# A change to a kernel

A Trainium2 kernel in raw Bass. Each change is traced through the code before it is run; then its result is given, and at the end why.

## The inputs

The reference program's inputs, by name, type and shape:

~~~text
x: float32 [6250, 256]
src: int32 [100000]
dst: int32 [100000]
L0_gnn_Wq: float32 [256, 256]
L0_gnn_bq: float32 [256]
L0_gnn_Wk: float32 [256, 256]
L0_gnn_bk: float32 [256]
L0_gnn_Wv: float32 [256, 256]
L0_gnn_bv: float32 [256]
L0_gnn_Wo: float32 [256, 256]
L0_gnn_bo: float32 [256]
L0_gnn_W1: float32 [256, 512]
L0_gnn_b1: float32 [512]
L0_gnn_W2: float32 [512, 256]
L0_gnn_b2: float32 [256]
L0_gnn_bn1_g: float32 [256]
L0_gnn_bn1_b: float32 [256]
L0_gnn_bn2_g: float32 [256]
L0_gnn_bn2_b: float32 [256]
L1_gnn_w1: float32 [256, 512]
L1_gnn_b1: float32 [512]
L1_gnn_eps1: float32 []
L1_gnn_w2: float32 [512, 512]
L1_gnn_b2: float32 [512]
L1_gnn_eps2: float32 []
L1_gnn_w3: float32 [512, 256]
L1_gnn_b3: float32 [256]
L1_gnn_eps3: float32 []
~~~

## The kernel

This version passes the check below. Parts that the changes do not touch are left out, as marked.

~~~python
import concourse.bass as bass
from concourse import mybir
from contextlib import ExitStack
import itertools
from collections import namedtuple
F32 = mybir.dt.float32
F32R = mybir.dt.float32r
BF16 = mybir.dt.bfloat16
I32 = mybir.dt.int32
ALU = mybir.AluOpType
ACT = mybir.ActivationFunctionType
AX = mybir.AxisListType
N = 6250
E = 100000
D = 256
HEADS = 8
# ... lines 17 to 19 left out
P = 128
NB = 125
BLOCKS = N // NB
# ... lines 23 to 26 left out
T = 17
RE = T * P
TW = D + HEADS
EPP = 800
EP = E // EPP
REC = 4
# ... lines 33 to 72 left out
        self.engine, self.sem, self.n = engine, sem, 0
# ... lines 74 to 81 left out
def build(nc, x, src, dst, Wq, bq, Wk, bk, Wv, bv, Wo, bo, W1, b1, W2, b2, g1, be1, g2, be2,
          w1, c1, eps1, w2, c2, eps2, w3, c3, eps3, out):
    edges = nc.dram_tensor("edge_records", (E + RE, REC), I32).ap()
    table0 = nc.dram_tensor("table0", (N, TW), F32).ap()
    table1 = nc.dram_tensor("table1", (N, 2 * D), F32R).ap()
# ... lines 87 to 92 stand in the diff
    spare_rows = iter(range(16))
    with ExitStack() as ctx:
        def sb(name, shape, dt=F32):
            return ctx.enter_context(nc.sbuf_tensor(name, shape, dt))
        banks = [ctx.enter_context(nc.psum_tensor(f"bank{n}", [P, 512], F32)) for n in range(8)]
        columns = ctx.enter_context(ExitStack())
        arena = columns.enter_context(nc.sbuf_tensor("arena", [P, 2 * N], F32, side="right"))
        hT = arena[:, :].rearrange("p (k n) -> p k n", k=2)
        record = [sb(f"record{s}", [P, T, REC], I32) for s in range(2)]
        relative = [sb(f"relative{s}", [P, T]) for s in range(2)]
        identity = sb("identity", [P, P])
# ... lines 104 to 120 left out
        def early_sb(name, shape, dt=F32):
            return early.enter_context(nc.sbuf_tensor(name, shape, dt))
        identity_bf = early_sb("identity_bf", [P, P], BF16)
# ... lines 124 to 135 left out
        def phase_semaphores(phase, clear_later=False):
# ... lines 137 to 142 left out
            def sem(name):
                in_use.append(nc.alloc_semaphore(name))
                return in_use[-1]
            phase.callback(clear)
            return sem
        def first_store(engine, stored):
            n = next(spare_rows)
            engine.dma_start(spare[n:n + 1, :], identity[0:1, :]).then_inc(stored, 16)
        def block_rows(table, b):
            return table[bass.ds(b * NB, NB), :]
        Place = namedtuple("Place", "b s i dense t u")
        def place(b, j=0):
            return Place(j * 4 + b, b % 2, j * 2 + b // 2, None, b % 4, j + b // 4)
        def node_columns(k, b):
# ... lines 157 to 162 stand in the diff
            dst_loaded = sem("dst_loaded")
            src_loaded = sem("src_loaded")
            edge_memset = sem("edge_memset")
# ... lines 166 to 179 left out
            def piece(at, n):
                return arena[0:EP, at:at + n]
            dst_int = piece(0, EPP + 2).bitcast(I32)
            dst_f = piece(802, EPP + 2)
            compared = piece(4804, EPP)
            src_int = piece(5604, EPP).bitcast(I32)
            whole = piece(6404, EPP).bitcast(I32)
            pair_all = piece(7204, 2 * EPP).rearrange("p (e c) -> p e c", c=2)
            eps_f = arena[:, 8872:8875]
            pair_tail = arena[0:ROWS, 8876:8876 + 2 * ROW]
            def early_tile(name, shape, dt=F32):
                return phase.enter_context(nc.sbuf_tensor(name, shape, dt))
# ... lines 192 to 221 left out
            def _(sp):
                sp.wait_ge(edge_memset, 1)
                sp.dma_start(dst_int[:, 1:EPP + 1], dst.rearrange("(p e) -> p e", e=EPP)).then_inc(dst_loaded, 16)
                dst_rows = dst.rearrange("(p e) -> p e", e=EPP)
                with nc.allow_non_contiguous_dma("one neighbour per partition"):
                    sp.dma_start(dst_int[1:EP, 0:1], dst_rows[0:EP - 1, EPP - 1:EPP]).then_inc(dst_loaded, 16)
                    sp.dma_start(dst_int[0:EP - 1, EPP + 1:EPP + 2], dst_rows[1:EP, 0:1]).then_inc(dst_loaded, 16)
                sp.dma_start(src_int, src.rearrange("(p e) -> p e", e=EPP)).then_inc(src_loaded, 16)
                for n, w in enumerate((Wq, Wk, Wv)):
                    sp.dma_start(wqkv_sb[:, :, n * D:(n + 1) * D], w.rearrange("(k p) n -> p k n", p=P)).then_inc(loaded, 16)
                for n, b in enumerate((bq, bk, bv)):
                    sp.dma_start(bqkv_sb[:, n * D:(n + 1) * D], b.partition_broadcast(NB)).then_inc(loaded, 16)
# ... lines 234 to 237 left out
                sp.dma_start(pairs[E // ROW:E // ROW + ROWS, :], pair_tail).then_inc(pair_stored, 16)
# ... lines 239 to 241 left out
            def _(act):
                with nc.allow_non_contiguous_dma("vectors of one value per channel"):
# ... lines 244 to 247 left out
                    for n, e in enumerate((eps1, eps2, eps3)):
                        act.dma_start(eps_f[:, n:n + 1], e.partition_broadcast(P)).then_inc(made, 16)
                act.wait_ge(made, 16 * (len(loads) + 3))
            @block.gpsimd
            def _(pool):
                order = InOrder(pool, pool_order)
                order.step(pool.memset(identity[:, :], 0.0))
                pool.affine_select(out=identity[:, :], in_=identity[:, :], compare_op=ALU.not_equal, fill=1.0,
                                   base=0, pattern=[[-1, P]], channel_multiplier=1).then_inc(masks, 1)
                order.step(pool.memset(end_mask[:, :], 0.0))
                pool.affine_select(out=end_mask[:, :], in_=end_mask[:, :], compare_op=ALU.not_equal, fill=1.0,
                                   base=-(T - 1) - (P - 1), pattern=[[1, T]], channel_multiplier=1)
                pool.iota(column[:, :], pattern=[[1, P]], base=0, channel_multiplier=0,
                          allow_small_or_imprecise_dtypes=True).then_inc(masks, 1)
                pool.iota(minus_base[:, :], pattern=[[-NB, BLOCKS]], base=0, channel_multiplier=0,
                          allow_small_or_imprecise_dtypes=True).then_inc(masks, 1)
# ... lines 264 to 266 left out
                pool.iota(row_steps[:, :], pattern=[[1, ROWS]], base=0, channel_multiplier=0,
                          allow_small_or_imprecise_dtypes=True).then_inc(masks, 1)
                pool.memset(all_ones[:, :], 1.0).then_inc(masks, 1)
                pool.iota(node[:, 0:1], pattern=[[0, 1]], base=0, channel_multiplier=1,
                          allow_small_or_imprecise_dtypes=True).then_inc(masks, 1)
                pool.iota(member_row[:, :], pattern=[[1, PER_CHUNK], [0, GB]], base=0, channel_multiplier=0,
                          allow_small_or_imprecise_dtypes=True).then_inc(masks, 1)
                pool.iota(cut_at[:, :], pattern=[[CHUNK * GD, CHUNKS_G]], base=0, channel_multiplier=GD,
                          allow_small_or_imprecise_dtypes=True).then_inc(masks, 1)
                pool.iota(code_steps[:, :], pattern=[[CHUNK * CODES, CHUNKS_G]], base=0, channel_multiplier=CODES,
                          allow_small_or_imprecise_dtypes=True).then_inc(masks, 1)
                pool.iota(last_place[:, :], pattern=[[1, EP]], base=-(EP - 1), channel_multiplier=0,
                          allow_small_or_imprecise_dtypes=True).then_inc(masks, 1)
# ... lines 280 to 359 left out
            def _(pe):
                pe.wait_ge(masks, 13)
                pe.wait_ge(lasts_ready, 1)
                pe.matmul(banks[0][0:EP, 0:EP], all_ones[:, :], lasts[:, :], start=True, stop=True).then_inc(lasts_spread, 1)
# ... lines 364 to 370 left out
                pe.matmul(banks[4][0:EP, 0:CHUNKS_G], last_place[:, :], next_first[:, :], start=False, stop=True).then_inc(ends_shifted, 1)
# ... lines 372 to 377 left out
        with ExitStack() as phase:
# ... lines 379 to 386 left out
            records_stored, later_loaded = sem("d_records_stored"), sem("d_later_loaded")
            pause_done = sem("d_pause_done")
            def tile(name, shape, dt=F32):
                return phase.enter_context(nc.sbuf_tensor(f"d_{name}", shape, dt))
# ... lines 391 to 426 left out
            def _(pool):
                pool.iota(low_iota[:, :], pattern=[[1, P]], base=0, channel_multiplier=0,
                          allow_small_or_imprecise_dtypes=True).then_inc(made, 1)
                pool.iota(code_iota[:, :], pattern=[[1, CODES]], base=0, channel_multiplier=0,
                          allow_small_or_imprecise_dtypes=True).then_inc(made, 1)
# ... lines 432 to 446 left out
            @block.sync
            def _(sp):
                sp.dma_start(edges[0:E, :].rearrange("(p e) c -> p (e c)", e=EPP),
# ... lines 450 to 455 stand in the diff
                    sp.wait_ge(summed_read, read_counts((d + 1) * NH)[0])
# ... lines 457 to 463 stand in the diff
            @block.vector
            def _(dve):
                order = InOrder(dve, dve_order)
# ... lines 467 to 474 left out
                for c in range(CHUNKS_G):
                    dve.wait_ge(lists_copied, c + 1)
                    for at, (g, k) in enumerate(groups_of(c)):
# ... lines 478 to 491 left out
            def _(act):
                def copy_lists(c):
                    act.wait_ge(lists_turned, c + 1)
                    act.activation(lists[:, c, :, :].rearrange("p k g -> p (k g)"), banks[7][:, 0:2 * CHUNK], ACT.Copy).then_inc(lists_copied, 1)
                copy_lists(0)
                for d in range(DENSE):
                    if d >= 2:
                        act.wait_ge(stage_stored[d % 2], 16 * (d // 2))
                    for h, (g0, g1) in enumerate(HALVES):
# ... lines 501 to 503 left out
                        act.activation(*evict(d, h), ACT.Copy).then_inc(summed_read, 1)
# ... lines 505 to 531 left out
        with ExitStack() as phase:
            sem = phase_semaphores(phase, clear_later=True)
            def pair(name):
                return [sem(f"{name}{s}") for s in range(2)]
            def tiles(name, shape):
                return [phase.enter_context(nc.sbuf_tensor(f"{name}{s}", shape, F32)) for s in range(2)]
# ... lines 538 to 609 left out
            def _(act):
                for s in range(2):
                    act.sem_inc(hT_ready[s], 1)
                def deviation(k):
                    act.wait_ge(var_ready[k.s], k.i + 1)
                    act.activation(std[k.s][:, :], two[k.s][:, 1:2], ACT.Sqrt, bias=eps_ln[0:NB, :]).then_inc(std_ready[k.s], 1)
                def keep_columns(k):
# ... lines 617 to 619 left out
                    act.activation(hTs[k.s][:, :, :].rearrange("p k n -> p (k n)"), t_ps[k.s][:, 0:2 * NB], ACT.Relu).then_inc(hTs_ready[k.s], 1)
                    for c in range(2):
                        last = act.activation(node_columns(c, k.b), t_ps[k.s][:, c * NB:(c + 1) * NB], ACT.Relu)
# ... lines 623 to 625 left out
            def _(pe):
                for s in range(2):
                    pe.sem_inc(norm_turned[s], 1)
                def turn(k):
                    pe.wait_ge(norm_ready[k.s], k.i + 1)
                    pe.wait_ge(hT_ready[k.s], k.i + 1)
                    for c in range(2):
                        last = pe.transpose(t_ps[k.s][:, c * NB:(c + 1) * NB], norm[k.s][:, c * P:(c + 1) * P], identity[0:NB, 0:NB])
# ... lines 634 to 642 left out
        with ExitStack() as phase:
            sem = phase_semaphores(phase, clear_later=True)
            def pair(name):
                return [sem(f"a_{name}{s}") for s in range(2)]
            def tiles(name, shape, dt=F32):
# ... lines 648 to 654 stand in the diff
                                                                 pair("max_selected"))
            node_ready, first_spread, last_spread = pair("node_ready"), pair("first_spread"), pair("last_spread")
            shifted_ready, weights_ready = pair("shifted_ready"), pair("weights_ready")
# ... lines 658 to 666 left out
            onehot_bf, onehotT = tiles("onehot_bf", [P, T, P], BF16), tiles("onehotT", [NB, T, P], BF16)
            last_flag, reset, data = tiles("last_flag", [P, T]), tiles("reset", [P, HEADS, T]), tiles("data", [P, HEADS, T])
            local, bias = tiles("local", [P, HEADS, T]), tiles("bias", [P, HEADS])
# ... lines 670 to 677 left out
            pause = phase.enter_context(nc.sbuf_tensor("a_pause", [P, 1], F32))
            column_bf = phase.enter_context(nc.sbuf_tensor("column_bf", [P, P], BF16))
            selected = tiles("selected", [NB, HEADS + 1])
# ... lines 681 to 689 stand in the diff
            SPLIT = 512 // SPREAD
            HALVES = [(0, SPLIT), (SPLIT, T)]
            SELECT, FACTOR, CARRY = SPREAD * SPLIT, SPREAD * (T - SPLIT), SPREAD * (T - SPLIT) + HEADS * T
            MOST = 4 * BLOCKS
            block = phase.enter_context(nc.Block())
            def edge_range(engine, b):
                lo = engine.value_load(first_edge[0:1, bass.ds(b, 1)], min_val=0, max_val=E)
                hi = engine.value_load(first_edge[0:1, bass.ds(b + 1, 1)], min_val=0, max_val=E)
# ... lines 698 to 703 left out
            def count_of(engine, reg):
                return engine.snap(reg, min_val=0, max_val=MOST)
            def next_round(engine, reg):
                engine.reg_add(reg, reg, 1)
                return engine.snap(reg, min_val=1, max_val=MOST)
# ... lines 709 to 718 left out
            def in_order_of_use(engine, one_round):
# ... lines 720 to 722 left out
                def further(s, b):
                    lo, hi = edge_range(engine, b)
                    with engine.If(hi > lo + RE):
                        with engine.Fori(lo + RE, hi, RE) as at:
# ... lines 727 to 737 left out
            def _(sp):
                rounds = counters(sp, "sp_rounds")
                def load_records(s, at):
# ... lines 741 to 746 stand in the diff
            def _(pool):
                rounds = counters(pool, "pool_rounds")
                def gather(s, beside=None):
                    found = None
                    before = count_of(pool, rounds[s])
                    wait_apart(pool, record_loaded[s], before * 16 + 16, 16)
                    wait_apart(pool, quarters_used[s], before * NQ + 1, 1)
                    for q, (j0, j1) in enumerate(QUARTERS):
                        for j in range(j0, j1):
# ... lines 756 to 761 left out
                            if j == j1 - 1 and q < NQ - 1:
                                wait_apart(pool, quarters_used[s], before * NQ + q + 2, 1)
                            if j == QUARTERS[0][1] and beside is not None:
# ... lines 765 to 768 left out
                    next_round(pool, rounds[s])
                    return found
                def further(s, found):
                    lo, hi = found
# ... lines 773 to 778 stand in the diff
                    further(1, gather(0, lambda: edge_range(pool, 2 * i + 1)))
                further(0, gather(1, lambda: edge_range(pool, BLOCKS - 2)))
                further(1, edge_range(pool, BLOCKS - 1))
            @block.vector
            def _(dve):
# ... lines 784 to 794 left out
                order.step(dve.tensor_copy(identity_bf[:, :], identity[:, :]))
# ... lines 796 to 810 left out
                def prepare_small(s, b):
# ... lines 812 to 818 left out
                    dve.sem_inc(bias_ready[s], 1)
                def prepare_onehot(s):
                    for j in range(T):
                        last = dve.tensor_scalar(onehot_bf[s][:, j, :], column_bf[:, :], relative[s][:, j:j + 1], None, ALU.is_equal)
                    last.then_inc(onehot_ready[s], 1)
# ... lines 824 to 826 left out
                def scores_of(s):
                    r = count_of(dve, rounds[s])
                    rows = gathered0[s].rearrange("p (j c) -> p j c", c=TW)
                    dve.wait_ge(prepared[s], r)
# ... lines 831 to 834 left out
                def scan_partitions(s, r):
                    dve.wait_ge(tops_turned[s], r)
                    dve.wait_ge(bias_copied[s], r)
# ... lines 838 to 898 left out
                def attend(s):
                    dve.wait_ge(quarters_used[s], count_of(dve, rounds[s]) * NQ + NQ)
# ... lines 901 to 944 left out
                def more_rounds(s, i):
                    b = 2 * i + s
                    lo, hi = edge_range(dve, b)
                    with dve.If(hi > lo + RE):
                        with dve.Fori(lo + RE, hi, RE) as at:
# ... lines 950 to 952 left out
                            order.step(dve.tensor_tensor(acc[s][:, :], acc[s][:, :], acc_ps[s][0:NB, 0:TW], ALU.add))
                            prepare_small(s, b)
                            prepare_onehot(s)
                            next_round(dve, rounds[s])
# ... lines 957 to 968 left out
                next_round(dve, rounds[0])
# ... lines 970 to 975 left out
                residual(1, PAIRS - 1)
                order.restart()
            @block.scalar
# ... lines 979 to 984 stand in the diff
                    act.dma_start(self_row[s][:, :], table0[bass.ds(b * NB, NB), 0:D]).then_inc(self_loaded[s], 16)
# ... lines 986 to 1006 stand in the diff
                    r = count_of(act, rounds[s])
                    rows = gathered0[s].rearrange("p (j c) -> p j c", c=TW)
                    act.wait_ge(shifted_ready[s], r)
                    if joined:
                        act.activation(rescale[s][:, :], rescale[s][:, :], ACT.Exp)
                    act.activation(node_ps[1][:, FACTOR:FACTOR + T * HEADS].rearrange("p (j h) -> p j h", h=HEADS), alpha2[s][:, :, :],
                                   ACT.Exp).then_inc(weights_ready[s], 1)
                    act.activation(rows[:, :, D:TW], alpha2[s][:, :, :], ACT.Exp).then_inc(sums_weighed[s], 1)
                    act.activation(run_m[s][:, :], node_m[s][:, :], ACT.Copy)
# ... lines 1016 to 1018 left out
                def copy_attended(s, i):
                    act.wait_ge(att_turned[s], i + 1)
                    act.activation(attT[s][:, :, :].rearrange("p k n -> p (k n)"), mix_ps[s][:, 256:256 + 2 * NB],
                                   ACT.Copy).then_inc(att_copied[s], 1)
                def first_round(s, i, before, done, after):
                    if before is not None:
# ... lines 1025 to 1031 stand in the diff
                    if after is not None:
                        widen(after[0])
                def more_rounds(s, i):
# ... lines 1035 to 1044 stand in the diff
                copy_attended(1, PAIRS - 1)
            @block.tensor
            def _(pe):
                rounds = counters(pe, "pe_rounds")
                for s in range(2):
                    pe.sem_inc(quarters_used[s], NQ)
                def sums(s, i, q):
                    r = count_of(pe, rounds[s])
# ... lines 1053 to 1056 left out
                        pe.wait_ge(sums_weighed[s], r)
                        pe.wait_ge(block_done[s], i + 1)
                    j0, j1 = QUARTERS[q]
                    for j in range(j0, j1):
# ... lines 1061 to 1080 stand in the diff
                def turn_carries(s, r):
# ... lines 1082 to 1088 stand in the diff
                                         start=(j == 0), stop=(j == T - 1))
# ... lines 1090 to 1095 stand in the diff
                        for j in range(j0, j1):
                            last = pe.matmul(half[:, (j - j0) * SPREAD:(j - j0 + 1) * SPREAD], onehotT[s][:, j, :], parts,
                                             start=True, stop=True)
                        last.then_inc(spread[s], 1)
                def turn_attended(s, i):
                    pe.wait_ge(attended[s], i + 1)
                    for k in range(2):
                        last = pe.transpose(mix_ps[s][:, 256 + k * NB:256 + (k + 1) * NB], self_row[s][:, k * P:(k + 1) * P],
                                            identity[0:NB, 0:NB])
                    last.then_inc(att_turned[s], 1)
                def project(s, i):
                    pe.wait_ge(att_copied[s], i + 1)
                    for m in range(2):
                        for k in range(2):
# ... lines 1110 to 1116 stand in the diff
                    turn_carries(s, r)
                    if before is not None:
                        sums(before[0], before[1], 2)
                    select_maxima(s, r)
# ... lines 1121 to 1130 stand in the diff
                        next_round(pe, rounds[after[0]])
                    sums(s, i, 0)
                    if before is not None:
                        project(*before)
                    sums(s, i, 1)
                def more_rounds(s, i):
                    lo, hi = edge_range(pe, 2 * i + s)
                    with pe.If(hi > lo + RE):
# ... lines 1139 to 1152 stand in the diff
                sums(1, PAIRS - 1, 3)
                turn_attended(1, PAIRS - 1)
                project(1, PAIRS - 1)
# ... lines 1156 to 1164 left out
        with ExitStack() as phase:
            sem = phase_semaphores(phase, clear_later=True)
            def pair(name):
                return [sem(f"f_{name}{s}") for s in range(2)]
# ... lines 1169 to 1172 left out
            hidden = [phase.enter_context(nc.sbuf_tensor(f"hidden{s}", [P, 4, NU], F32)) for s in range(2)]
            up_ps, down_ps = [banks[0:2], banks[2:4]], banks[4:6]
            block = phase.enter_context(nc.Block())
            def unit_columns(k, u):
                return hT[:, k, bass.ds(u * NU, NU)]
# ... lines 1178 to 1212 left out
            def _(act):
                act.wait_ge(variance_ready, 1)
                act.activation(spread[:, :], moments[:, :, 1], ACT.Sqrt, bias=eps_bn[:, :]).then_inc(spread_ready, 1)
                def rectify(s, i):
                    act.wait_ge(up_ready[s], i + 1)
                    for m in range(4):
                        act.activation(hidden[s][:, m, :], up_ps[s][m // 2][:, (m % 2) * NU:(m % 2 + 1) * NU], ACT.Relu,
                                       bias=b1T[:, m:m + 1]).then_inc(hidden_ready[s], 1)
# ... lines 1221 to 1251 left out
        with ExitStack() as phase:
            sem = phase_semaphores(phase)
            def pair(name):
                return [sem(f"g_{name}{s}") for s in range(2)]
            def tiles(name, shape, count=2):
                return [phase.enter_context(nc.sbuf_tensor(f"g_{name}{s}", shape, F32)) for s in range(count)]
# ... lines 1258 to 1292 left out
            def _(act):
# ... lines 1294 to 1298 left out
                act.activation(spread[:, :], moments[:, :, 1], ACT.Sqrt, bias=eps_bn[:, :]).then_inc(spread_ready, 1)
                act.wait_ge(affine_ready, 1)
                def affine(k):
                    act.wait_ge(turned[k.s], k.i + 1)
                    for m in range(2):
                        last = act.activation(yT[k.s][:, m, :], node_columns(m, k.b), ACT.Identity, bias=shift[:, m:m + 1],
                                              scale=gain[:, m:m + 1])
                    last.then_inc(normed[k.s], 1)
                def keep_x1(k):
# ... lines 1308 to 1311 left out
                    act.activation(x1_sb[k.t][:, :], y_ps[k.s][0:NB, 0:D], ACT.Copy).then_inc(x1_ready[k.s], 1)
                def deviation(k):
                    act.wait_ge(stats_ready[k.s], k.i + 1)
                    act.wait_ge(centred[k.s], k.i + 1)
                    act.activation(std[k.s][:, :], two[k.s][:, 1:2], ACT.Sqrt, bias=eps_ln[0:NB, :]).then_inc(std_ready[k.s], 1)
                def rectify(k):
                    act.wait_ge(centred[k.s], k.i + 2)
                    act.wait_ge(lower_ready[k.s], k.i + 1)
                    act.activation(h_sb[k.s][:, :], norm[k.s][:, :], ACT.Relu).then_inc(h_ready[k.s], 1)
                def keep_upper(k):
                    act.wait_ge(upper_cut[k.s], k.i + 1)
                    act.activation(rows_first[:, bass.ds(k.b, 1), 0:D].rearrange("p o c -> p (o c)"), upper[k.s][:, :],
                                   ACT.Copy).then_inc(upper_ready[k.s], 1)
# ... lines 1325 to 1371 left out
            def _(pool):
# ... lines 1373 to 1377 left out
                def store_rows(k):
                    wait_apart(pool, upper_ready[k.s], k.i + 2, 2)
                    wait_apart(pool, lower_ready[k.s], k.i + 2, 2)
                    pool.dma_start(block_rows(table1, k.b), rows_first[:, bass.ds(k.b, 1), :].rearrange("p o c -> p (o c)")).then_inc(rows_stored, 16)
# ... lines 1382 to 1386 left out
        def mixed_layer(n, table):
# ... lines 1388 to 1392 left out
            with ExitStack() as phase:
                sem = phase_semaphores(phase, clear_later=(n == 0))
                def pair(name):
                    return [sem(f"l{n}_{name}{s}") for s in range(2)]
                def tiles(name, shape, dt=F32, count=2):
                    return [phase.enter_context(nc.sbuf_tensor(f"l{n}_{name}{s}", shape, dt)) for s in range(count)]
                QUARTERS = [(0, 4), (4, 8), (8, 12), (12, T)]
# ... lines 1400 to 1408 left out
                onehot_ready, sums_ready, sums_read, z_ready = (pair("onehot_ready"), pair("sums_ready"), pair("sums_read"),
# ... lines 1410 to 1438 left out
                sum_ps, turn_ps, product_ps, hidden_ps = banks[0:2], banks[2:4], banks[4:6], banks[6:8]
# ... lines 1440 to 1474 left out
                def count_of(engine, reg):
                    return engine.snap(reg, min_val=0, max_val=4 * BLOCKS)
# ... lines 1477 to 1479 left out
                def _(sp):
                    rounds, few = counters(sp, "sp_r"), counters(sp, "sp_f")
                    def load_weights():
                        if last_layer:
                            sp.dma_start(c3_sb[:, :], c3.partition_broadcast(NB)).then_inc(weights_loaded, 16)
# ... lines 1485 to 1487 left out
                    def load_few(k):
# ... lines 1489 to 1491 left out
                        with sp.Fori(lo, hi, OV) as at:
                            sp.wait_ge(few_used[k.t], few_of(sp, few[k.t]) + 1)
                            sp.dma_start(few_record[k.t][:, :], edges[bass.ds(at, OV), :]).then_inc(few_loaded[k.t], 16)
                            sp.reg_add(few[k.t], few[k.t], 1)
                    def load_records(k):
# ... lines 1497 to 1499 left out
                        with sp.Fori(lo, hi, RE) as at:
                            sp.wait_ge(round_gathered[k.t], count_of(sp, rounds[k.t]) + 1)
                            sp.dma_start(record[k.t][:, :, :].rearrange("p j c -> p (j c)"),
                                         edges[bass.ds(at, RE), :].rearrange("(p j) c -> p (j c)", j=T)).then_inc(record_loaded[k.t], 16)
# ... lines 1504 to 1516 left out
                def _(pool):
# ... lines 1518 to 1532 left out
                    def gather(k):
# ... lines 1534 to 1536 left out
                        with pool.Fori(lo, hi, RE) as at:
                            g = buffer_of(k)
                            wait_apart(pool, record_loaded[k.t], count_of(pool, rounds[k.t]) * 16 + 16, 16)
# ... lines 1540 to 1553 left out
                def _(dve):
# ... lines 1555 to 1574 left out
                    def onehots(k):
# ... lines 1576 to 1579 left out
                        with dve.Fori(lo, hi, RE) as at:
# ... lines 1581 to 1585 left out
                            dve.wait_ge(quarters_used[g], count_of(dve, seen[k.t]) * NQ + NQ)
# ... lines 1587 to 1589 left out
                            last.then_inc(onehot_ready[k.t], 1)
# ... lines 1591 to 1630 left out
                def _(act):
# ... lines 1632 to 1636 left out
                    def load_part(k, c, later=0):
# ... lines 1638 to 1640 left out
                        act.dma_start(packed[r][:, 0:h1 - h0, :].rearrange("p h n -> p (h n)"),
                                      adjacency[bass.ds(k.b + later, 1), :, h0 * NB:h1 * NB].rearrange("o p x -> (o p) x")).then_inc(part_loaded[r], 16)
                    def cast_part(u, c):
# ... lines 1644 to 1646 left out
                        act.activation(part[r][:, 0:h1 - h0, :].rearrange("p h n -> p (h n)"),
                                       packed[r][:, 0:h1 - h0, :].rearrange("p h n -> p (h n)"), ACT.Copy).then_inc(part_cast[r], 1)
# ... lines 1649 to 1661 left out
                    def copy_turned(k):
                        act.wait_ge(sum_turned[k.s], k.i + 2)
                        act.activation(zT[k.s][:, :, :].rearrange("p k n -> p (k n)"), turn_ps[k.s][:, 0:k_tiles * NB],
                                       ACT.Copy).then_inc(zT_ready[k.s], 1)
                    def rectify(k):
                        act.wait_ge(hidden_product[k.s], k.i + 1)
                        for m in range(4):
                            act.activation(hiddenT[k.s][:, m, :], hidden_ps[k.s][:, m * NB:(m + 1) * NB], ACT.Relu,
                                           bias=c1T[:, m:m + 1]).then_inc(hidden_ready[k.s], 1)
                    def store(k):
                        s = k.s
                        if not last_layer:
                            act.wait_ge(product[s], k.i + 1)
                            act.wait_ge(stored[s], (k.i + 1) * 16)
                            act.activation(result[s][:, :], product_ps[s][0:NB, 0:width], ACT.Copy).then_inc(result_ready[s], 1)
# ... lines 1677 to 1688 left out
                def _(pe):
# ... lines 1690 to 1702 left out
                    def sums(k):
# ... lines 1704 to 1721 left out
                        else:
                            pe.matmul(total, zeros[:, 0:NB], zeros[:, 0:row_width], start=True, stop=True)
                            with pe.Fori(lo, hi, RE) as at:
                                g = buffer_of(k)
                                pe.wait_ge(onehot_ready[k.t], count_of(pe, rounds[k.t]) + 1)
                                before = count_of(pe, emptied[g])
                                for q, (j0, j1) in enumerate(QUARTERS):
                                    pe.wait_ge(rows_gathered[g][q], (before + 1) * (16 * (j1 - j0)))
# ... lines 1730 to 1762 left out
        def wide_layer(n, table, w):
            k_tiles = w // P
            with ExitStack() as phase:
                sem = phase_semaphores(phase)
                def pair(name):
                    return [sem(f"l{n}_{name}{s}") for s in range(2)]
                def tiles(name, shape):
                    return [phase.enter_context(nc.sbuf_tensor(f"l{n}_{name}{s}", shape, F32)) for s in range(2)]
                QUARTERS = [(0, 4), (4, 8), (8, 12), (12, T)]
# ... lines 1772 to 1775 left out
                onehot_ready, sums_ready, sums_read, z_ready = (pair("onehot_ready"), pair("sums_ready"), pair("sums_read"),
# ... lines 1777 to 1803 left out
                sum_ps, turn_ps, product_ps, tabled_ps = banks[0:2], banks[2], banks[3], banks[4:8]
# ... lines 1805 to 1859 left out
                def count_of(engine, reg):
                    return engine.snap(reg, min_val=0, max_val=4 * BLOCKS)
                @block.sync
                def _(sp):
                    rounds = counters(sp, "sp_r")
                    few = counter(sp, "sp_f")
                    def load_few(lo, hi):
                        with sp.Fori(lo, hi, OV) as at:
                            sp.wait_ge(few_used, few_of(sp, few) + 1)
                            sp.dma_start(few_record[:, :], edges[bass.ds(at, OV), :]).then_inc(few_loaded, 16)
                            sp.reg_add(few, few, 1)
                    def load_block(s, i):
# ... lines 1872 to 1874 left out
                        else:
                            t = record_of(s, i)
                            with sp.Fori(lo, hi, RE) as at:
                                sp.wait_ge(round_gathered[t], count_of(sp, rounds[t]) + 1)
                                sp.dma_start(record[t][:, :, :].rearrange("p j c -> p (j c)"),
                                             edges[bass.ds(at, RE), :].rearrange("(p j) c -> p (j c)", j=T)).then_inc(record_loaded[t], 16)
# ... lines 1881 to 1885 left out
                def _(pool):
# ... lines 1887 to 1906 left out
                    def gather(s, i):
# ... lines 1908 to 1913 left out
                        with pool.Fori(lo, hi, RE) as at:
                            wait_apart(pool, record_loaded[t], count_of(pool, rounds[t]) * 16 + 16, 16)
# ... lines 1916 to 2145 left out
~~~

## The check

Each version is built for the chip and then run in the instruction-level simulator with its race detector on. The run must end, and the outputs must be finite and agree with the reference within bounds. A version can fail by a data race, a semaphore race, a deadlock, NaN or inf, wrong values, a read of memory that it has not written, or a refusal by the build. The simulator fills memory that was never written with NaN and refuses most reads of bytes that still belong to an earlier tile.

## Change 1, to the kernel above

~~~diff
--- before.py
+++ after.py
@@ -87,6 +87,7 @@
     table2 = nc.dram_tensor("table2", (N, HID), F32).ap()
     table3 = nc.dram_tensor("table3", (N, D), F32).ap()
     x1 = nc.dram_tensor("x1", (N, D), F32).ap()
+    dst_list = nc.dram_tensor("dst_list", (E + RE,), F32).ap()
     pairs = nc.dram_tensor("pair_records", (E // ROW + ROWS, 2 * ROW), F32).ap()
     adjacency = nc.dram_tensor("adjacency", (BLOCKS, P, BLOCKS * NB), BF16).ap()
     spare = nc.dram_tensor("spare", (16, P), F32).ap()
@@ -157,6 +158,7 @@
             return hT[:, k, bass.ds(b * NB, NB)]
         record_all = arena[0:EP, 1604:1604 + EPP * REC].rearrange("p (e c) -> p e c", c=REC)
         tail = arena[:, 8804:8804 + T * REC].rearrange("p (e c) -> p e c", c=REC)
+        dst_all = arena[0:EP, 803:803 + EPP]
         with ExitStack() as phase:
             sem = phase_semaphores(phase, clear_later=True)
             loaded = sem("weights_loaded")
@@ -450,6 +452,9 @@
                              record_all.bitcast(I32).rearrange("p e c -> p (e c)")).then_inc(records_stored, 16)
                 sp.dma_start(edges[E:E + RE, :].rearrange("(p e) c -> p (e c)", e=T),
                              tail.bitcast(I32).rearrange("p e c -> p (e c)")).then_inc(records_stored, 16)
+                sp.dma_start(dst_list[0:E].rearrange("(p e) -> p e", e=EPP), dst_all).then_inc(records_stored, 16)
+                with nc.allow_non_contiguous_dma("the nodes of the edges behind the last one"):
+                    sp.dma_start(dst_list[E:E + RE].rearrange("(p e) -> p e", e=T), tail[:, :, 1]).then_inc(records_stored, 16)
                 for tile, w in ((wo_sb, Wo), (wf1_sb, W1), (wf2_sb, W2)):
                     sp.dma_start(tile[:, :, :], w.rearrange("(k p) n -> p k n", p=P)).then_inc(later_loaded, 16)
                 for d, b in enumerate(BUILT):
@@ -457,7 +462,7 @@
                     if d >= POOL_FROM:
                         sp.wait_ge(summed_taken, read_counts((d + 1) * NH)[1])
                     sp.dma_start(adjacency[b, :, :], stage[d % 2][:, :, :].rearrange("p h n -> p (h n)")).then_inc(stage_stored[d % 2], 16)
-                sp.wait_ge(records_stored, 32)
+                sp.wait_ge(records_stored, 64)
                 sp.wait_ge(later_loaded, 48)
                 sp.wait_ge(stage_stored[0], 16 * (DENSE - DENSE // 2))
                 sp.wait_ge(stage_stored[1], 16 * (DENSE // 2))
@@ -648,7 +653,8 @@
                 return [phase.enter_context(nc.sbuf_tensor(f"a_{name}{s}", shape, dt)) for s in range(2)]
             record_loaded, rows_gathered, quarters_used = pair("record_loaded"), pair("rows_gathered"), pair("quarters_used")
             onehot_wide = pair("onehot_wide")
-            onehot_ready, T_ready, T_copied, prepared = pair("onehot_ready"), pair("T_ready"), pair("T_copied"), pair("prepared")
+            onehot_ready, wide_loaded, apart_ready, prepared = pair("onehot_ready"), pair("wide_loaded"), pair("apart_ready"), pair("prepared")
+            nodes_made = sem("a_nodes_made")
             bias_ready, bias_turned, bias_copied = pair("bias_ready"), pair("bias_turned"), pair("bias_copied")
             scan1_ready, tops_turned = pair("scan1_ready"), pair("tops_turned")
             scan_ready, carry_ready, ends_ready, max_selected = (pair("scan_ready"), pair("carry_ready"), pair("ends_ready"),
@@ -681,9 +687,10 @@
             self_alpha = phase.enter_context(nc.sbuf_tensor("self_alpha", [NB, BLOCKS, HEADS], F32))
             score_parts = phase.enter_context(nc.sbuf_tensor("score_parts", [NB, BLOCKS, 3, HEADS], BF16))
             score_rest = phase.enter_context(nc.sbuf_tensor("score_rest", [NB, BLOCKS, HEADS], F32))
-            turn_ps, acc_ps, mix_ps, node_ps = banks[0:2], banks[2:4], banks[4:6], banks[6:8]
+            dst_wide, apart = tiles("dst_wide", [NB, RE]), tiles("apart", [NB, RE], BF16)
+            minus_node = phase.enter_context(nc.sbuf_tensor("a_minus_node", [NB, BLOCKS], F32))
+            acc_ps, mix_ps, node_ps = banks[2:4], banks[4:6], banks[6:8]
             spread_sum = phase.enter_context(nc.sbuf_tensor("a_spread_sum", [P, T, 2 * HEADS], F32))
-            CHUNKS = [(c, min(c + 4, T)) for c in range(0, T, 4)]
             QUARTERS = [(0, 4), (4, 8), (8, 12), (12, T)]
             NQ = len(QUARTERS)
             SPREAD = 3 * 2 * HEADS
@@ -741,6 +748,8 @@
                     sp.wait_ge(ends_ready[s], count_of(sp, rounds[s]) + 1)
                     sp.dma_start(record[s][:, :, :].rearrange("p j c -> p (j c)"),
                                  edges[bass.ds(at, RE), :].rearrange("(p j) c -> p (j c)", j=T)).then_inc(record_loaded[s], 16)
+                    sp.wait_ge(apart_ready[s], count_of(sp, rounds[s]) + 1)
+                    sp.dma_start(dst_wide[s][:, :], dst_list[bass.ds(at, RE)].partition_broadcast(NB)).then_inc(wide_loaded[s], 16)
                     next_round(sp, rounds[s])
                 in_order_of_use(sp, load_records)
             @block.gpsimd
@@ -773,6 +782,8 @@
                     with pool.If(hi > lo + RE):
                         with pool.Fori(lo + RE, hi, RE):
                             gather(s)
+                pool.iota(minus_node[:, :], pattern=[[-NB, BLOCKS]], base=0, channel_multiplier=-1,
+                          allow_small_or_imprecise_dtypes=True).then_inc(nodes_made, 1)
                 gather(0)
                 with pool.Fori(0, PAIRS - 1) as i:
                     further(0, gather(1, lambda: edge_range(pool, 2 * i)))
@@ -979,6 +990,9 @@
             def _(act):
                 rounds = counters(act, "act_rounds")
                 act.wait_ge(tables_ready, 1)
+                act.wait_ge(nodes_made, 1)
+                for s in range(2):
+                    act.sem_inc(apart_ready[s], 1)
                 def begin_block(s, i):
                     b = 2 * i + s
                     act.wait_ge(block_done[s], i + 1)
@@ -986,21 +1000,22 @@
                     act.activation(run_max[s][:, :], scores[:, bass.ds(b, 1), :].rearrange("p o h -> p (o h)"), ACT.Copy)
                     act.activation(node_parts[s][:, :, 0:HEADS], score_parts[:, bass.ds(b, 1), :, :].rearrange("p o k h -> p (o k) h"),
                                    ACT.Copy).then_inc(block_begun[s], 1)
-                def prepare(s):
+                def prepare(s, b):
                     before = count_of(act, rounds[s])
                     rec = record[s][:, :, :].bitcast(F32)
                     act.wait_ge(bias_ready[s], before + 1)
                     act.activation(reset[s][:, :, 1:T], rec[:, 1:T, 2].unsqueeze(1).broadcast_to([P, HEADS, T - 1]), ACT.Copy)
                     act.wait_ge(bias_turned[s], before + 1)
                     act.activation(biasT[s][:, :], mix_ps[s][0:HEADS, P:2 * P], ACT.Copy).then_inc(bias_copied[s], 1)
-                    for c, (j0, j1) in enumerate(CHUNKS):
-                        act.wait_ge(T_ready[s], before * len(CHUNKS) + c + 1)
-                        act.activation(onehotT[s][:, j0:j1, :].rearrange("p j e -> p (j e)"),
-                                       turn_ps[c % 2][0:NB, 0:(j1 - j0) * P], ACT.Copy).then_inc(
-                                           T_copied[s] if j1 < T else prepared[s], 1)
+                    act.wait_ge(wide_loaded[s], before * 16 + 16)
+                    act.activation(apart[s][:, :], dst_wide[s][:, :], ACT.Abs, bias=minus_node[:, bass.ds(b, 1)]).then_inc(apart_ready[s], 1)
+                    act.wait_ge(apart_ready[s], before + 2)
+                    act.activation(onehotT[s][:, :, :], apart[s][:, :].rearrange("n (p j) -> n j p", j=T), ACT.Relu,
+                                   bias=1.0, scale=-1.0).then_inc(prepared[s], 1)
                     next_round(act, rounds[s])
                 def widen(s):
                     r = count_of(act, rounds[s])
+                    act.wait_ge(onehot_ready[s], r)
                     act.wait_ge(quarters_used[s], r * NQ)
                     act.activation(onehot[s][:, :, :], onehot_bf[s][:, :, 0:NB], ACT.Copy).then_inc(onehot_wide[s], 1)
                 def weights(s, joined):
@@ -1025,7 +1040,7 @@
                         self_exp(*before)
                     begin_block(s, i)
                     if after is not None:
-                        prepare(after[0])
+                        prepare(after[0], 2 * after[1] + after[0])
                     weights(s, False)
                     if before is not None:
                         copy_attended(*before)
@@ -1035,10 +1050,10 @@
                     lo, hi = edge_range(act, 2 * i + s)
                     with act.If(hi > lo + RE):
                         with act.Fori(lo + RE, hi, RE) as at:
-                            prepare(s)
+                            prepare(s, 2 * i + s)
                             widen(s)
                             weights(s, True)
-                prepare(0)
+                prepare(0, 0)
                 widen(0)
                 over_blocks(act, first_round, more_rounds)
                 self_exp(1, PAIRS - 1)
@@ -1061,20 +1076,10 @@
                         last = pe.matmul(acc_ps[s][0:NB, 0:TW], onehot[s][:, j, :], rows[:, j, :], start=(j == 0), stop=(j == T - 1),
                                          skip_group_check=True)
                     last.then_inc(quarters_used[s], 1)
-                def prepare(s, chunks):
+                def prepare(s):
                     before = count_of(pe, rounds[s])
-                    if chunks[0] == 0:
-                        pe.wait_ge(bias_ready[s], before + 1)
-                        pe.transpose(mix_ps[s][0:HEADS, P:2 * P], bias[s][:, :], identity[:, :]).then_inc(bias_turned[s], 1)
-                        pe.wait_ge(onehot_ready[s], before + 1)
-                    for c in chunks:
-                        j0, j1 = CHUNKS[c]
-                        if c >= 2:
-                            pe.wait_ge(T_copied[s], before * (len(CHUNKS) - 1) + c - 1)
-                        for j in range(j0, j1):
-                            last = pe.matmul(turn_ps[c % 2][:, (j - j0) * P:(j - j0 + 1) * P], onehot_bf[s][:, j, :], identity_bf[:, :],
-                                             start=True, stop=True)
-                        last.then_inc(T_ready[s], 1)
+                    pe.wait_ge(bias_ready[s], before + 1)
+                    pe.transpose(mix_ps[s][0:HEADS, P:2 * P], bias[s][:, :], identity[:, :]).then_inc(bias_turned[s], 1)
                 def turn_tops(s, r):
                     pe.wait_ge(scan1_ready[s], r)
                     pe.transpose(mix_ps[s][0:HEADS, 0:P], local[s][:, :, T - 1], identity[:, :]).then_inc(tops_turned[s], 1)
@@ -1082,7 +1087,7 @@
                     wait_apart(pe, scan_ready[s], r, 1)
                     pe.transpose(node_ps[1][:, CARRY:CARRY + HEADS], scanned[s][:, 0:P], identity[0:HEADS, 0:HEADS]).then_inc(carry_ready[s], 1)
                 def select_maxima(s, r):
-                    pe.wait_ge(prepared[s], r)
+                    pe.wait_ge(onehot_ready[s], r)
                     pe.wait_ge(ends_ready[s], r + 1)
                     for j in range(T):
                         last = pe.matmul(node_ps[0][0:P, SELECT:SELECT + 3 * (HEADS + 1)], onehot_bf[s][:, j, :], ends_parts[s][:, :, j, :],
@@ -1090,6 +1095,7 @@
                     last.then_inc(max_selected[s], 1)
                 def spread_nodes(s, r):
                     pe.wait_ge(block_begun[s], 1)
+                    pe.wait_ge(prepared[s], r)
                     pe.wait_ge(node_ready[s], r)
                     parts = node_parts[s][:, :, :].rearrange("p k c -> p (k c)")
                     for half, (j0, j1), spread in zip(node_ps, HALVES, (first_spread, last_spread)):
@@ -1110,7 +1116,6 @@
                             last = pe.matmul(acc_ps[s][:, m * NB:(m + 1) * NB], wo_sb[:, k, m * P:(m + 1) * P], attT[s][:, k, :],
                                              start=(k == 0), stop=(k == 1))
                     last.then_inc(projected[s], 1)
-                every = range(len(CHUNKS))
                 def first_round(s, i, before, done, after):
                     r = count_of(pe, rounds[s])
                     turn_tops(s, r)
@@ -1121,10 +1126,8 @@
                     if before is not None:
                         sums(before[0], before[1], 3)
                     if after is not None:
-                        prepare(after[0], every[0:2])
+                        prepare(after[0])
                     spread_nodes(s, r)
-                    if after is not None:
-                        prepare(after[0], every[2:])
                     if before is not None:
                         turn_attended(*before)
                     if after is not None:
@@ -1139,14 +1142,14 @@
                         with pe.Fori(lo + RE, hi, RE) as at:
                             sums(s, i, 2)
                             sums(s, i, 3)
-                            prepare(s, every)
+                            prepare(s)
                             next_round(pe, rounds[s])
                             r = count_of(pe, rounds[s])
                             for step in (turn_tops, turn_carries, select_maxima, spread_nodes):
                                 step(s, r)
                             sums(s, i, 0)
                             sums(s, i, 1)
-                prepare(0, every)
+                prepare(0)
                 next_round(pe, rounds[0])
                 over_blocks(pe, first_round, more_rounds)
                 sums(1, PAIRS - 1, 2)
~~~

### Trace

1. Hunks in order.
- DRAM `dst_list` (E+RE, F32) is added, with view `dst_all` = arena[0:125, 803:1603].
- Phase d: two more stores on `records_stored`; its final wait goes from 32 to 64.
- Attention semaphores: `T_ready`/`T_copied` become `wide_loaded`/`apart_ready`; `nodes_made` is new.
- Tiles `dst_wide`, `apart`, `minus_node` are added; `turn_ps` (banks 0 and 1) and `CHUNKS` go.
- SP loads `dst_wide`; Pool makes `minus_node`.
- ACT builds `onehotT` by Abs and Relu; `widen` gains a wait on `onehot_ready`; `prepare` gains `b`.
- PE `prepare` keeps only the bias transpose; `select_maxima` waits `onehot_ready`; `spread_nodes` waits `prepared`; the second half of `prepare` before `turn_attended` disappears.

2. Stores. `dst_f = piece(802, 802)` spans 802..1603, so columns 803..1602 are the 800 owned edges without the two neighbours, and `record_all` starts at 1604. The early DVE lines that fill `dst_f` and the tail are left out. Four stores of 16 give 64, matching the full wait. Largest `at` is below E, so `at + RE` stays below E+RE. The broadcast reads 2176 floats per partition, and the strided tail store has 2176 short runs in all, below the 65,535-per-engine limit. In bounds.

3. Arithmetic. `minus_node[n,b]` = -125b - n from the iota with base 0. Abs gives |dst - 125b - n|; for block 3, node 4, dst 379 it is 0, dst 380 gives 1. BF16 holds 0 and 1 exactly, and every larger integer rounds to at least 2. Relu(1 - x) gives 1 only for 0. Edge `p*17+j` lands at `onehotT[n,j,p]` by `"n (p j) -> n j p"`, matching the record layout. Neighbouring blocks' edges give 0. Values agree with the old transpose. An ACTIVATE may take immediate or per-partition scale and bias, per the Trainium skill's ScalarE page.

4. Does `dst_wide` get overwritten early? ACT sets `apart_ready` to 1 once. SP waits count+1: trip 0 needs 1, trip 1 needs 2 (after Abs 0), trip n needs n+1. ACT waits `wide_loaded` 16, 32, ..., 16n+16; only one load per slot is in flight, so each full count is one load's. Between Abs and Relu stands `apart_ready >= before + 2`, which is 2 on trip 0 and n+2 on trip n: exactly Abs n. The read after write is fenced.

5. Can startup lock? Pool's iota precedes `gather(0)` and waits on nothing printed. SP issues the record load before its wait for `apart_ready`. On later trips `ends_ready` already needs the earlier round's scores, which need `prepared`, behind Abs. No cycle in the printed waits.

6. `onehotT` overwritten while PE still reads? Relu n follows ACT's wait `bias_turned >= before + 1`. PE issues that transpose after `spread_nodes` of the same slot's previous round, and matmuls complete in program order per the TensorE page. Ordered. `spread_nodes` now waits `prepared[s], r` before reading, so the producer is covered too. `select_maxima` reads `onehot_bf`, and `onehot_ready >= r` is attached to DVE's last write. `widen` takes the same wait with r after `next_round`: 1 on the first trip. Correct counts.

7. Removed waits. PE's old second call `prepare(after[0], every[2:])` held `pe.wait_ge(T_copied[s], ...)` for chunks 2, 3 and 4. ACT issues `biasT` before the first chunk copy, on a strict FIFO, so that wait also put PE behind ACT's read of `mix_ps[s][0:HEADS, P:2 * P]`. Straight after it came `turn_attended(*before)`. What takes its place?

8. Take a middle trip with s = 1: `before` and `after` both lie on slot 0. PE now runs: bias transpose into `mix_ps[0][0:8,128:256]` with `bias_turned[0]`; `spread_nodes(1, r)`; then `turn_attended` writing `mix_ps[0]` columns 256..505. ACT, after `bias_turned[0]`, reads columns 128..255 of the same bank, partitions 0..7. Both touch quadrant 0 of bank 4, and PE's write comes while nothing printed has confirmed ACT's read.

9. Could `spread_nodes(1)` order it? It waits `block_begun[1]` (ACT, issued before `prepare`), `prepared[1]` (the other slot, a trip earlier) and `node_ready[1]`. None of these follows the `biasT` read for slot 0. `bias_copied[0]` is waited on by DVE in `scan_partitions(0, r)`, for the new round.

10. Could `attended[0]` order it? DVE's `attend` waits `quarters_used[s]` for `rounds*NQ + NQ`, which holds only before `next_round` of the new slot-0 round; otherwise it would ask for sums PE issues later. `scores_of` and `scan_partitions` of the new round use the count after `next_round`, so their waits on `prepared[0]` and `bias_copied[0]` fall after `attend` begins. The lines that increment `attended` (901-944) are left out, so a later signal cannot be excluded, but no printed wait gives the order. PE's `project` waits `att_copied` only afterwards.

11. Does disjoint column space save it? The Trainium skill's PSUM page says that different engines touching one bank and quadrant at once collide even on disjoint columns, and that the guard belongs to the bank. ACT can also be late, since `reset` precedes its `bias_turned` wait. In `more_rounds` the case is different: `turn_tops` waits `scan1_ready`, behind DVE's wait on `prepared`, which closes it there.

12. Remaining places. New tiles add 2*8704 + 2*4352 + 200 = 26312 bytes per partition; the total cannot be formed from the printed lines. `scores_of` waits `prepared`, now on Relu, still behind the `reset` and `biasT` activations on the FIFO.

13. Weighing. Data, counts and the new buffers hold. The remaining fault is the lost `T_copied` order between ACT's `biasT` read and PE's `turn_attended` write in one `mix_ps` bank. The forecast is a PSUM bank conflict reported by the race detector at the first trip with both `before` and `after`; the hidden DVE lines and the unknown space total leave doubt.

Verdict before the run: it fails with a data race (chance of passing: 35 in 100).

### Result

The version failed with a data race.

~~~text
PsumBankConflict: PSUM bank conflict (core 0): PE WRITE(bank4) and the earlier Activation READ(bank4) both use PSUM bank 4, partitions 0-31, and nothing orders them: the earlier instruction is Activation instruction #651 and engine PE is only synchronized with Activation instructions through #649.
Prior Instruction I-11414 : ACT Activation wait:S[a_bias_turned0]>=R[Activation_tmp_11409] out=[dt.float32@a_biasT0_set:[[128, 8], [1, 128]]] in=[dt.float32@bank4_set+128:[[512, 8], [1, 128]], 0, 1, 0] func=ActivationFunctionType.Copy  update:S[a_bias_copied0]++1
Current Instruction I-12310 :  PE Matmult wait:S[a_attended0]>=1 out=[dt.float32@bank4_set+256:[[512, 128], [1, 125]]] in=[dt.float32@identity_set:[[128, 125], [1, 125]], dt.float32@a_self_row0_set:[[256, 125], [1, 128]]] start_tensor_calc=True stop_tensor_calc=True is_transpose=True tile_size=(128, 128) tile_position=(0, 0) 
~~~

## Trying a fix

Steps 7 to 10 found it: PE's I-12310, waiting a_attended0 >= 1, writes bank4+256 while Activation #651 (I-11414) reads bank4+128; PE is synchronized only through #649. The removed T_copied wait ordered them. PE needs bias_copied for the new round before turn_attended.

~~~diff
--- before.py
+++ after.py
@@ -1130,4 +1130,6 @@
                     spread_nodes(s, r)
                     if before is not None:
+                        if after is not None:
+                            pe.wait_ge(bias_copied[after[0]], count_of(pe, rounds[after[0]]) + 1)
                         turn_attended(*before)
                     if after is not None:
~~~

The count is taken before next_round, so plus one names exactly the biasT copy that the new transpose feeds. ACT reaches that copy without a later PE signal, as T_copied already required at this place, so no deadlock should follow. The next increment needs a later PE transpose, so the wait races with nothing. What remains is a second fault hidden behind the first, likely in left-out DVE or ACT lines; a pass is the more probable outcome. Chance of passing: 82 in 100.

The patched version passed the check.

The pass confirms that the wait on `bias_copied` orders ACT's `biasT` read before `turn_attended`, and no second fault showed; the patched version was not run on a chip. The patch cures the fault and keeps the whole change. It gives up the overlap of the attended transposes with that copy, as the passing kernel did. `more_rounds` is unpatched; its order leans on left-out DVE lines, and nothing printed shows whether the run entered its loop.

## Why change 1 failed

The deciding rule, in the message and in the Trainium skill's PSUM page, goes by bank and 32-partition quadrant, so disjoint columns do not help. Before the change the `T_copied` wait in `prepare(after[0], every[2:])` protected these lines. The page measured a TensorE write against a ScalarE read at disjoint columns: error 1004, mostly wrong data read. A chip would be harmed whenever the two overlap; not run.

The trace in hindsight. The forecast was right, by the right cause. Step 7 decided it, seeing that the deleted `T_copied` wait also covered the `biasT` read; steps 8 to 11 hold and follow it to the bank. Step 10 left room for an order through the left-out lines that increment `attended`; the message settles that doubt, since the transpose holds that wait and is still unordered with the read. Step 11's closing of `more_rounds` also leans on unprinted lines before `scan1_ready`; the pass bears it out only if the run entered that loop. The space total that step 12 left open is settled: the build went through.

To carry over. When a block of copies through PSUM is removed, list the accesses on the same engine that its waits also covered, and check that each later access to those banks by another engine, read or write, is still ordered after them, by bank and quadrant rather than by column.
